# A change to a kernel

A Trainium2 kernel in raw Bass. Each change is traced through the code before it is run; then its result is given, and at the end why.

## The inputs

From the reference program:

~~~python
kernel_name = 'mk_audio_tower_d1_tok_audfeat512_r4_ba0586'
~~~

The reference program's inputs, by name, type and shape:

~~~text
x: float32 [16, 8008, 1]
L0_tok_W: float32 [128, 64]
L0_tok_pos_embed: float32 [1, 250, 128]
L0_attn_A: float32 [2, 128, 16]
L0_attn_D_skip: float32 [2, 128]
L0_attn_WB: float32 [2, 128, 16]
L0_attn_bB: float32 [2, 16]
L0_attn_WC: float32 [2, 128, 16]
L0_attn_bC: float32 [2, 16]
L0_attn_Wdt: float32 [2, 128, 128]
L0_attn_bdt: float32 [2, 128]
L0_attn_Wlin: float32 [2, 128, 128]
L0_attn_blin: float32 [2, 128]
L0_attn_Wdec: float32 [128, 128]
L0_attn_bdec: float32 [128]
L0_ffn_Wr: float32 [128, 8]
L0_ffn_br: float32 [8]
L0_ffn_W1: float32 [8, 128, 512]
L0_ffn_b1: float32 [8, 512]
L0_ffn_W2: float32 [8, 512, 128]
L0_ffn_b2: float32 [8, 128]
~~~

## The kernel

This version passes the check below. Parts that the changes do not touch are left out, as marked.

~~~python
import numpy as np
import concourse.bass as bass
from concourse import mybir
from contextlib import ExitStack
SEQS, LENGTH, CHANNELS, STATES, LAYERS = 16, 249, 128, 16, 2
PATCH, STRIDE = 64, 32
EXPERTS, HIDDEN, TOP = 8, 512, 2
PER_TILE = 2
TOK = PER_TILE * LENGTH
TILES = SEQS // PER_TILE
TOKENS = SEQS * LENGTH
SLOTS = TILES * LAYERS
GROUPS = CHANNELS // (128 // STATES)
GCH = CHANNELS // GROUPS
BANK = 512
CHUNK = 125
CHUNKS = 4
# ... lines 18 to 21 left out
BLOCKS = (TOKENS * TOP) // 128 + EXPERTS
# ... lines 23 to 29 left out
def audio_tower(nc, x_rows, w_tok, pos, a_cols, w_dt, w_b, w_c, w_lin, w_dec, vecs, w_r, b_r, w_up, w_down,
# ... lines 31 to 34 left out
    ALU, ACT, AX = mybir.AluOpType, mybir.ActivationFunctionType, mybir.AxisListType
    with ExitStack() as ctx:
        def sb(name, shape, dt=f32):
            return ctx.enter_context(nc.sbuf_tensor(name, shape, dt))
        def sem(name):
            return ctx.enter_context(nc.semaphore(name))
        rows = sb("rows", [PATCH, SEQS, LENGTH])
        wtok = sb("wtok", [PATCH, CHANNELS])
        pos2 = sb("pos2", [128, PER_TILE, LENGTH])
        acol = sb("acol", [128, LAYERS, GROUPS])
        wdt = sb("wdt", [128, LAYERS, 128])
        wb16 = sb("wb16", [128, LAYERS, STATES])
        wc16 = sb("wc16", [128, LAYERS, STATES])
        wb = sb("wb", [128, LAYERS, STATES, GCH])
        wc = sb("wc", [128, LAYERS, STATES, GCH])
        wlin = sb("wlin", [128, LAYERS, 128])
        wdec = sb("wdec", [128, 128])
        NV = 14
        vec = sb("vec", [128, NV])
        bdt, bbr, bcr, dsk, bln = (lambda l, k=k: vec[:, 2 * k + l:2 * k + l + 1] for k in range(5))
        bdec, epsc, zero, one = (vec[:, 10 + k:11 + k] for k in range(4))
        spread_in = sb("spread_in", [128, 8, 128])
        spreadr = sb("spreadr", [128, 8, 128], f32r)
        gath = sb("gath", [128, 4, 32])
        mean_w = sb("mean_w", [128, 128])
        ident = sb("ident", [128, 128])
        wr = sb("wr", [128, EXPERTS])
# ... lines 62 to 65 left out
        before_in = sb("before_in", [CHUNK, CHUNK])
        beforeb = sb("beforeb", [CHUNK, CHUNK], bf16)
# ... lines 68 to 76 left out
        hT = sb("hT", [128, TILES * TOK])
        Y = [sb(f"Y{l}", [128, TOK]) for l in range(LAYERS)]
# ... lines 79 to 86 left out
        cen_w = sb("cen_w", [128, 128])
        dskip = sb("dskip", [128, LAYERS, 128])
        act_y = sb("act_y", [128, TOK])
        lin1 = sb("lin1", [128, TOK])
# ... lines 91 to 93 left out
        dx = sb("dx", [128, TOK])
        dt_hi, dt_lo, dx_hi, dx_lo = (sb(n, [128, TOK], f32r) for n in ("dt_hi", "dt_lo", "dx_hi", "dx_lo"))
        cen = sb("cen", [128, TOK])
        sq = sb("sq", [128, TOK])
        rstd = sb("rstd", [128, TOK])
        h_s = sb("h_s", [128, CHUNKS * CHUNK])
        rcen = sb("rcen", [128, TOK])
        rsq = sb("rsq", [128, TOK])
        rrstd = sb("rrstd", [128, TOK])
        xn = sb("xn", [128, CHUNKS * CHUNK])
# ... lines 104 to 111 left out
        taken = sb("taken", E3, bf16)
        fill = sb("fill", [128, EXPERTS])
# ... lines 114 to 119 left out
        htok = sb("htok", [CHUNK, TILES, CHUNKS * CHANNELS])
# ... lines 121 to 124 left out
        tab = sb("tab", [128, 3])
        table = sb("table", [1, 2, BLOCKS], i32)
# ... lines 127 to 130 left out
        def lay(store, at, n, parts=128):
# ... lines 132 to 138 left out
        psum = ctx.enter_context(nc.psum_tensor("psum", [128, 8 * BANK], f32))
        def bank(k, n=TOK, p=128):
            return psum[0:p, k * BANK:k * BANK + n]
        def up_out(b, f):
            at = (2 * b + f // 2) * BANK + 128 * (f % 2)
# ... lines 144 to 149 stand in the diff
        hc_done, nsum_done = sem("hc_done"), sem("nsum_done")
        diag_done, abs_done, zexp_done, zlog_done = (sem(n) for n in ("diag_done", "abs_done", "zexp_done", "zlog_done"))
        relu_done, lin_done, linb_done = sem("relu_done"), sem("lin_done"), sem("linb_done")
        dec_done, resid_done = sem("dec_done"), sem("resid_done")
        tok_done, h_done, cenm_done, cen_done = sem("tok_done"), sem("h_done"), sem("cenm_done"), sem("cen_done")
        sq_done, var_done, ln_done, rstd_done, y0_done = (sem(n) for n in ("sq_done", "var_done", "ln_done", "rstd_done", "y0_done"))
        wdt_done, z_done, dt_done, dx_done = (sem(n) for n in ("wdt_done", "z_done", "dt_done", "dx_done"))
        hi_done, dtlo_done, dxlo_done, s_in = sem("hi_done"), sem("dtlo_done"), sem("dxlo_done"), sem("s_in")
        wb_done, b_ready, wc_done, c_ready = (sem(n) for n in ("wb_done", "b_ready", "wc_done", "c_ready"))
# ... lines 159 to 162 left out
        r_filled = sem("r_filled")
        r_pick, r_sum, r_moved = (sem("r_" + n) for n in ("pick", "sum", "moved"))
        scattered, spare_in, pad_set, padded = (sem(n) for n in ("scattered", "spare_in", "pad_set", "padded"))
        t_step, t_cols, t_rows, t_ready = (sem(n) for n in ("t_step", "t_cols", "t_rows", "t_ready"))
# ... lines 167 to 171 left out
        yb_in = [sem(f"yb_in{b}") for b in range(4)]
        half_sum, summed = sem("half_sum"), sem("summed")
        out_done = sem("out_done")
# ... lines 175 to 197 stand in the diff
            return (i % 4) * 4 + i // 4
        def scatter_half(h, layer):
            return 1 - parity_of(h, layer)
        def tile_of(tensor, t):
# ... lines 202 to 229 stand in the diff
            sp.dma_start(down_all[:], w_down).then_inc(moe_in, 16)
            sp.wait_ge(pad_set, 2)
            for k in range(BLOCKS - FEWEST):
# ... lines 233 to 236 left out
            def place_split(x, par):
                first_hi, second_hi, lo_x = ((2 * x + 1, 2 * x + 2, x + 1) if isinstance(x, int) else
                                             (sp.snap(2 * x + 1), sp.snap(2 * x + 2), sp.snap(x + 1)))
                for n, (S, hi, lo, lo_done) in enumerate(((S_dt, dt_hi, dt_lo, dtlo_done), (S_dx, dx_hi, dx_lo, dxlo_done))):
                    sp.wait_ge(hi_done, (first_hi, second_hi)[n])
                    sp.dma_start(S[par][0:64, 0, :].bitcast(f32), hi[0:64, :].bitcast(f32)).then_inc(s_in, 16)
                    sp.dma_start(S[par][64:128, 1, :].bitcast(f32), hi[64:128, :].bitcast(f32)).then_inc(s_in, 16)
                    sp.wait_ge(lo_done, lo_x)
# ... lines 245 to 251 stand in the diff
            sp.wait_ge(pad_set, 3)
            for e in range(EXPERTS):
                end = sp.value_load(ends[0:1, e:e + 1], min_val=0, max_val=SPARE - 128)
# ... lines 255 to 286 left out
        def _(pool):
# ... lines 288 to 295 left out
            def scatter(t, j, k):
                if j == 0 and k == 0:
# ... lines 298 to 300 left out
                    if not isinstance(t, int):
                        nc.gpsimd.tensor_tensor(held[:], ident[0:1, 0:1], ident[0:1, 0:1], ALU.mult)
# ... lines 303 to 310 stand in the diff
                    pool.wait_ge(scan_done, 16 * h + i + 1)
                    if not (early(h, 1) and i < 8):
                        pool.wait_ge(nsum_done, 4 * h + i // 4 - 1)
                    nc.gpsimd.tensor_tensor(hc[i % 8][:], state[i % 4][:], C[par][:], ALU.mult).then_inc(hc_done, 1)
                    if project and i == at["dt_lo"]:
                        low_dt(project[0])
                    if route[2] is not None and i in at["scatters"]:
                        scatter(route[2], scatter_half(h, layer), at["scatters"].index(i))
# ... lines 319 to 341 left out
                for b in range(2):
                    store_rows(b, turns[b], turns[b + 1], nth)
# ... lines 344 to 350 stand in the diff
                    act.wait_ge(dt_done, x)
                nc.scalar.activation(zpre[:], bank(PRE), ACT.Identity, bias=bdt(layer)).then_inc(z_done, 1)
            def z_abs(x):
                act.wait_ge(z_done, x + 1)
                nc.scalar.activation(zexp[:], zpre[:], ACT.Abs).then_inc(abs_done, 1)
            def z_exp(x):
                act.wait_ge(abs_done, x + 1)
                nc.scalar.activation(zexp[:], zexp[:], ACT.Exp, scale=-1.0).then_inc(zexp_done, 1)
            def z_log(x):
                act.wait_ge(zexp_done, x + 1)
                nc.scalar.activation(zexp[:], zexp[:], ACT.Ln, bias=one).then_inc(zlog_done, 1)
            def b_rows(x, par, layer):
                act.wait_ge(wb_done, x + 1)
                if not early(x, 2):
                    act.wait_ge(b_done, 16 * (x - 1))
                nc.scalar.activation(B[par][:], bank(PRE), ACT.Identity, bias=bbr(layer)).then_inc(b_ready, 1)
            def c_rows(x, par, layer):
                act.wait_ge(wc_done, x + 1)
                if not early(x, 2):
                    act.wait_ge(hc_done, 16 * (x - 1))
                nc.scalar.activation(C[par][:], bank(PRE), ACT.Identity, bias=bcr(layer)).then_inc(c_ready, 1)
            def high_dt(x):
                act.wait_ge(dt_done, x + 1)
                if not early(x, 1):
                    act.wait_ge(s_in, 128 * x)
                if not early(x, 2):
                    act.wait_ge(exp_done, 16 * (x - 1))
                    act.wait_ge(b_done, 16 * (x - 1))
                nc.scalar.copy(dt_hi[:], dt[:]).then_inc(hi_done, 1)
# ... lines 380 to 413 stand in the diff
                    act.wait_ge(r_xn, t)
                nc.scalar.copy(rcen[:], bank(k)).then_inc(r_cen, 1)
# ... lines 416 to 418 left out
            def route_log(t, k=POST):
                act.wait_ge(r_var, t + 1)
                nc.scalar.activation(rrstd[:], bank(k), ACT.Ln, bias=epsc).then_inc(r_ln, 1)
            def route_rstd(t):
                act.wait_ge(r_ln, t + 1)
                nc.scalar.activation(rrstd[:], rrstd[:], ACT.Exp, scale=-0.5).then_inc(r_rstd, 1)
# ... lines 425 to 457 stand in the diff
                    if not (early(h, 1) and i < 4):
                        act.wait_ge(scan_done, 16 * h + i - 3)
# ... lines 460 to 497 left out
                    if project:
# ... lines 499 to 511 left out
                        if i == at["dt_hi"]:
                            high_dt(x)
# ... lines 514 to 534 stand in the diff
            def relus(b, n):
                act.wait_ge(up_done, n)
                for f in (0, 1):
                    ins = nc.scalar.activation(hid[b][:, f, :], up_out(b, f), ACT.Relu,
                                               bias=up_w[b][:, HIDDEN + f:HIDDEN + f + 1])
# ... lines 540 to 564 left out
            with act.Fori(0, TILES) as t:
# ... lines 566 to 570 left out
                act.dma_start(tile[:, 3 * CHUNK:TOK, :].rearrange("a p d -> p (a d)"),
                              yb[0:CHUNK_TOK[3], bass.ds(t, 1), 0, 3, :].rearrange("p t d -> p (t d)")).then_inc(out_done, 16)
# ... lines 573 to 579 stand in the diff
            nc.vector.memset(padding[:, CHANNELS:ROW].bitcast(i32), NOWHERE).then_inc(pad_set, 1)
# ... lines 581 to 590 stand in the diff
                for wide, narrow in ((wb, wb16), (wc, wc16)):
                    nc.vector.tensor_copy(wide[:, l, :, :],
                                          narrow[:, l, :].unsqueeze(2).to_broadcast([128, STATES, GCH])).then_inc(consts, 1)
            def normal(t, h):
# ... lines 595 to 616 left out
            def route_norm(t):
                dve.wait_ge(r_rstd, t + 1)
# ... lines 619 to 632 stand in the diff
                elif n == 2:
                    nv.tensor_tensor(prob[:], prob[:], over_experts(small_k[:]), ALU.subtract).then_inc(r_shift, 1)
# ... lines 635 to 658 left out
                elif n == 18:
                    if not early(t, 1):
                        dve.wait_ge(r_prefix, t)
# ... lines 662 to 671 stand in the diff
                elif n == 21:
                    dve.wait_ge(r_pick, t + 1)
                    for choice in range(TOP):
                        ins = nv.tensor_reduce(seat_f[:, choice, :], (pick, same)[choice][:], AX.X, ALU.add)
# ... lines 676 to 689 left out
            STEPS = 18
            normal(0, None)
# ... lines 692 to 699 stand in the diff
                    nc.vector.tensor_tensor(bank(DX + i % 3), bank(DX + i % 3), B[par][:], ALU.mult).then_inc(b_done, 1)
                def chain(ops, t, i, half):
                    for n, where in ops.items():
                        if where == i + half / 2:
                            route_op(t, n)
                dve.wait_ge(b_ready, h + 1)
                drive(0)
                for i in range(GROUPS):
                    if i + 1 < GROUPS:
                        drive(i + 1)
                    if route[1] is not None:
                        chain(at["r_chain"], route[1], i, 0)
                    if route[3] is not None:
                        chain(at["r_seat_chain"], route[3], i, 0)
                    dve.wait_ge(exp_done, 16 * h + i + 1)
                    dve.wait_ge(b_done, 16 * h + i + 1)
                    if not (early(h, 1) and i < 4):
                        dve.wait_ge(hc_done, 16 * h + i - 3)
                    nc.vector.tensor_tensor_scan(state[i % 4][:], decay[i % 4][:].rearrange("p b t -> p (b t)"),
                                                 bank(DX + i % 3), 0.0, ALU.mult, ALU.add).then_inc(scan_done, 1)
                    if embed is not None and i == at["normal"]:
                        normal(embed, h)
                    if project:
                        x, l, _ = project
                        if i == at["dt"]:
                            step(x)
                        if i == at["dx"]:
                            step_times_y(x, l)
                        if i == at["dx_lo"]:
                            low_dx(x)
                    if route[1] is not None:
                        if i == at["r_xn"]:
                            route_norm(route[1])
                        chain(at["r_chain"], route[1], i, 1)
                    if route[3] is not None:
# ... lines 735 to 748 stand in the diff
                ins.then_inc(t_step, 1)
# ... lines 750 to 767 left out
            link(nc.vector.tensor_tensor(tab[:, 2:3], tab[:, 2:3], spare, ALU.mult))
            link(nc.vector.tensor_tensor(tab[:, 0:1], tab[:, 0:1], tab[:, 2:3], ALU.add))
            link(nc.vector.tensor_tensor(tmp, here, expert, ALU.mult))
            nc.vector.tensor_reduce(tab[:, 1:2], tmp, AX.X, ALU.add).then_inc(t_cols, 1)
            dve.wait_ge(t_rows, 1)
            nc.vector.tensor_copy(table[:].rearrange("a c m -> a (c m)"), bank(4, 2 * BLOCKS, 1)).then_inc(t_ready, 1)
            dve.wait_ge(moe_in, 32)
            dve.wait_ge(t_ready, 1)
            def copy_down(e, b):
                nc.vector.tensor_copy(down_w[b][:], down_all[:, bass.ds(e, 1), :].rearrange("p e n -> p (e n)")).then_inc(down_copied, 1)
# ... lines 778 to 780 left out
            def relus(b, n):
                dve.wait_ge(up_done, n)
                for f in (2, 3):
                    ins = nc.vector.tensor_scalar(hid[b][:, f, :], up_out(b, f),
# ... lines 785 to 817 left out
            def combine(t, fetched, q):
                dve.wait_ge(yb_in[q], fetched)
                for choice in range(TOP):
                    if choice:
                        dve.wait_ge(half_sum, t + 1)
                    for k in range(CHUNKS):
# ... lines 824 to 826 left out
                        ins = nc.vector.scalar_tensor_tensor(
# ... lines 828 to 831 left out
            with dve.Fori(0, TILES // 4) as j:
                for q in range(4):
# ... lines 834 to 855 stand in the diff
                if layer == 0:
                    pe.wait_ge(y0_done, ready)
                else:
                    pe.wait_ge(linb_done, ready)
                if not early(x, 1):
                    pe.wait_ge(c_ready, x)
                if embed is not None:
                    pe.wait_ge(ln_done, embed + 1)
                nc.tensor.matmul(bank(PRE), wdt[:, layer, :], Y[layer][:], start=True, stop=True).then_inc(wdt_done, 1)
# ... lines 865 to 868 left out
            def project_c(x, layer):
# ... lines 870 to 886 stand in the diff
                for quad in range(4):
                    ins = nc.tensor.matmul(psum[32 * quad:32 * quad + 32, NSUM * BANK:NSUM * BANK + TOK],
                                           dskip[:, layer, 32 * quad:32 * quad + 32], Y[layer][:], start=True, stop=False)
                ins.then_inc(diag_done, 1)
            def sum_states(h, k):
                pe.wait_ge(hc_done, 16 * h + 4 * k + 4)
                for i in range(4 * k, 4 * k + 4):
                    quad = group(i) // 4
# ... lines 895 to 946 stand in the diff
                    g = group(i)
                    if not (early(h, 1) and i < 2):
# ... lines 949 to 957 left out
                    if i == at["diag"]:
                        skip_term(h, layer)
# ... lines 960 to 966 stand in the diff
                        sum_states(h, i // 4 - 1)
# ... lines 968 to 985 stand in the diff
                            variance(embed)
# ... lines 987 to 1015 stand in the diff
                                       ident[0:BLOCKS, 0:BLOCKS], start=True, stop=True)
            ins.then_inc(t_rows, 1)
            def turn_x(q, nth, m):
                pe.wait_ge(xg_in[q], 16 * nth)
                nc.tensor.transpose(bank(6 + q % 2, 128), xg[q][:, 0:CHANNELS], ident[:]).then_inc(turned, 1)
            def up(b, m):
                pe.wait_ge(xT_ready, m + 1)
                pe.wait_ge(up_copied, m + 1)
                for f in range(FCH):
                    ins = nc.tensor.matmul(up_out(b, f),
# ... lines 1026 to 1057 left out
    at = lambda n: g["L0_attn_" + n]
# ... lines 1059 to 1063 left out
    spread = np.zeros((128, 8, 128), np.float32)
    gather = np.zeros((128, 4, 32), np.float32)
# ... lines 1066 to 1069 left out
    before = np.triu(np.ones((CHUNK, CHUNK), np.float32), 1)
# ... lines 1071 to 1100 left out
~~~

## The check

Each version is built for the chip and then run in the instruction-level simulator with its race detector on. The run must end, and the outputs must be finite and agree with the reference within bounds. A version can fail by a data race, a semaphore race, a deadlock, NaN or inf, wrong values, a read of memory that it has not written, or a refusal by the build. The simulator fills memory that was never written with NaN and refuses most reads of bytes that still belong to an earlier tile.

## Change 1, to the kernel above

~~~diff
--- before.py
+++ after.py
@@ -144,6 +144,7 @@
             return psum[:, at:at + 128]
         DT, DX, NSUM, POST, PRE = 0, 2, 5, 6, 7
         param_in, tok_in, moe_in = sem("param_in"), sem("tok_in"), sem("moe_in")
+        embed_in, centre_set = sem("embed_in"), sem("centre_set")
         consts = sem("consts")
         rep_dt, rep_dx = sem("rep_dt"), sem("rep_dx")
         exp_done, b_done, scan_done = sem("exp_done"), sem("b_done"), sem("scan_done")
@@ -175,23 +176,23 @@
         block = ctx.enter_context(nc.Block())
         def run_slots(engine, slot):
             def pair(t, a, b, c):
-                slot(2 * t - 1, layer=0, after=(t - 2, 1), project=(2 * t, 1, 2 * t - 2), late=False, embed=t + 1 if a else None,
+                slot(2 * t - 1, layer=0, after=(t - 2, 1), project=(2 * t, 1, 2 * t - 2), embed=t + 1 if a else None,
                      route=(t - 2, None, t - 3 if b else None, t - 3 if b else None))
                 if c:
-                    slot(2 * t, layer=1, after=(t, 0), project=(2 * t + 1, 0, t + 2), late=False, embed=None,
+                    slot(2 * t, layer=1, after=(t, 0), project=(2 * t + 1, 0, t + 2), embed=None,
                          route=(None, t - 2, t - 3 if b else None, None))
-            slot(0, layer=0, after=None, project=(1, 0, 2), late=True, embed=1)
-            slot(1, layer=0, after=(0, 0), project=(2, 1, 1), late=True, embed=2)
-            slot(2, layer=1, after=(1, 0), project=(3, 0, 3), late=False, embed=None)
+            slot(0, layer=0, after=None, project=(1, 0, 2), embed=1)
+            slot(1, layer=0, after=(0, 0), project=(2, 1, 1), embed=2)
+            slot(2, layer=1, after=(1, 0), project=(3, 0, 3), embed=None)
             pair(2, True, False, True)
             with engine.Fori(3, TILES - 1) as t:
                 pair(t, True, True, True)
             pair(TILES - 1, False, True, False)
             h = 2 * TILES - 2
-            slot(h, layer=1, after=(TILES - 1, 0), project=(h + 1, 1, h), late=True, embed=None,
+            slot(h, layer=1, after=(TILES - 1, 0), project=(h + 1, 1, h), embed=None,
                  route=(None, TILES - 3, TILES - 4, None))
-            slot(h + 1, layer=1, after=(TILES - 2, 1), project=None, late=False, embed=None,
-                 route=(TILES - 2, None, TILES - 3, TILES - 3))
+            slot(h + 1, layer=1, after=(TILES - 2, 1), project=None, embed=None,
+                 route=(TILES - 2, TILES - 2, TILES - 3, TILES - 3))
         def parity_of(h, layer):
             return h % 2 if isinstance(h, int) else 1 - layer
         def group(i):
@@ -202,28 +203,42 @@
             return tensor[:, bass.ds(t * TOK, TOK)]
         def early(x, n):
             return isinstance(x, int) and x < n
-        def place(late, seating):
-            at = dict(wdt=0, z=1, abs=2, wb=3, exp=3, b=4, ln=4, dt=5, wc=5, c=6, dt_hi=6, dx=6, dt_lo=7, dx_hi=8, dx_lo=9,
-                      sum3=2, relu=4, diag=6, lin=8, lin_b=9, dec=10, resid=12,
-                      tok=9, h=10, cenm=12, cen=13, sq=13, var=14, lnv=14, rstd=15, normal=15)
-            at.update(r_cenm=13, r_cen=14, r_sq=15,
-                      r_var=1, r_ln=2, r_rstd=3, r_xn=4, r_logit=5, r_pexp=7, r_trh=9, r_htok=10, r_trx=10, r_staged=12,
-                      r_prefix=0,
-                      r_chain={**{n: 5.5 + n / 2 for n in range(3)}, **{n: 7.5 + (n - 3) / 2 for n in range(3, 19)}},
+        def place(h, layer):
+            h = h if isinstance(h, int) else None
+            first, second, before_last, last = (h == k for k in (0, 1, SLOTS - 2, SLOTS - 1))
+            def project(o):
+                return dict(wdt=o, z=o + 1, abs=o + 2, wb=o + 3, exp=o + 3, b=o + 4, ln=o + 4, dt=o + 5, wc=o + 6, c=o + 7,
+                            dx=o + 6, dt_hi=o + 7, dt_lo=o + 8, dx_hi=o + 9, dx_lo=o + 10)
+            at = dict(sum3=3, relu=4, diag=7, lin=8, lin_b=9, dec=11, resid=12,
+                      tok=9, h=10, cenm=12, cen=13, sq=13, var=15, lnv=15, rstd=15, normal=15,
+                      r_cenm=14, r_cen=14, r_sq=15, r_var=1, r_ln=2, r_rstd=3, r_xn=3, r_logit=6, r_pexp=9, r_trh=10, r_htok=11,
+                      r_trx=13, r_staged=14, r_prefix=0,
+                      r_chain={**{n: 5.5 + n / 2 for n in range(3)}, **{n: 8 + (n - 3) / 2 for n in range(3, 19)}},
                       r_seat_chain={n: 1.5 + (n - 19) / 2 for n in range(19, 24)},
-                      scatters=(6, 8, 10, 12) if seating else (0, 3, 6, 9))
-            if late:
-                at.update(wdt=10, z=11, wb=11, abs=12, b=12, wc=12, exp=13, ln=14, c=14, dt=15, dx=15, dt_hi=15, dt_lo=15,
-                          dx_hi=15, dx_lo=15, r_trh=3, r_htok=4, r_trx=5, r_staged=9, scatters=(0, 2, 4, 6),
-                          tok=0, h=1, cenm=2, cen=3, sq=4, var=5, lnv=6, rstd=7, normal=8)
+                      scatters=(5, 7, 9, 11) if layer == 0 else (0, 2, 4, 6), **project(layer))
+            if first:
+                at.update(diag=0, tok=None, h=None, cenm=None, cen=None, sq=None, var=None, lnv=None, rstd=None, normal=0,
+                          **project(3))
+            if second or before_last:
+                at.update(sum3=2, relu=3, diag=5, lin=5, lin_b=6, wdt=7, z=8, abs=9, wb=9, exp=10, b=11, ln=11, dt=10, wc=12,
+                          c=13, dx=11, dt_hi=13, dx_hi=14, dt_lo=12, dx_lo=13,
+                          tok=0, h=1, cenm=3, cen=4, sq=4, var=6, lnv=6, rstd=7, normal=6,
+                          r_trh=0, r_htok=1, r_trx=14, r_staged=15, r_logit=8, r_pexp=11,
+                          r_chain={**{n: 7 + n / 2 for n in range(3)}, **{n: 10 + (n - 3) // 3 * 0.5 * 2 for n in range(3, 19)}})
+            if last:
+                at.update(sum3=2, relu=3, diag=5, lin=5, lin_b=6, dec=7, resid=8, r_cenm=9, r_cen=10, r_sq=11, r_var=12, r_ln=13,
+                          r_rstd=14, r_xn=14, r_trh=11, r_htok=12, r_logit=None, r_pexp=None, r_trx=None, r_staged=None,
+                          r_chain={}, scatters=(5, 7, 9, 11))
             return at
-        PARAM_DMAS = 19
-        CONSTS = 2 + 4 + 1 + 2 * LAYERS + LAYERS + 5
+        PARAM_DMAS = 15
+        CONSTS = 4 + 3 + 3 + LAYERS * 3
         @block.sync
         def _(sp):
-            for dst, src in ((wtok[:], w_tok), (wdt[:], w_dt), (wb16[:], w_b), (wc16[:], w_c), (vec[:], vecs),
-                             (acol[:], a_cols), (pos2[:, 0, :], pos), (pos2[:, 1, :], pos), (spread_in[:], spread),
-                             (gath[:], gather), (wlin[:], w_lin), (wdec[:], w_dec), (ident[:], eye), (before_in[:], before),
+            for dst, src in ((wtok[:], w_tok), (ident[:], eye), (pos2[:, 0, :], pos), (pos2[:, 1, :], pos)):
+                sp.dma_start(dst, src).then_inc(embed_in, 16)
+            for dst, src in ((wdt[:], w_dt), (vec[:], vecs), (wb16[:], w_b), (wc16[:], w_c),
+                             (acol[:], a_cols), (spread_in[:], spread),
+                             (gath[:], gather), (wlin[:], w_lin), (wdec[:], w_dec), (before_in[:], before),
                              (wr[:], w_r), (brr[:], b_r), (sml[:], small), (plc[:, 0, :], places[:, 0, :]), (plc[:, 1, :], places[:, 1, :])):
                 sp.dma_start(dst, src).then_inc(param_in, 16)
             sp.dma_start(up_all[:], w_up).then_inc(moe_in, 16)
@@ -245,7 +260,7 @@
                     sp.dma_start(S[par][64:128, 0, :].bitcast(f32), lo[0:64, :].bitcast(f32)).then_inc(s_in, 16)
                     sp.dma_start(S[par][0:64, 1, :].bitcast(f32), lo[64:128, :].bitcast(f32)).then_inc(s_in, 16)
             place_split(0, 0)
-            def slot(h, layer, after, project, late, embed, route=(None,) * 4):
+            def slot(h, layer, after, project, embed, route=(None,) * 4):
                 if project:
                     place_split(project[0], 1 - parity_of(h, layer))
             run_slots(sp, slot)
@@ -303,8 +318,8 @@
                 n = CHUNK_TOK[k]
                 nc.gpsimd.indirect_dma_start(out=queue, out_offset=bass.IndirectOffsetOnAxis(ap=seats[0:n, j, k:k + 1], axis=0),
                                              in_=staged[0:n, j, k, :], in_offset=None).then_inc(scattered, 16)
-            def slot(h, layer, after, project, late, embed, route=(None,) * 4):
-                at = place(late, route[3] is not None)
+            def slot(h, layer, after, project, embed, route=(None,) * 4):
+                at = place(h, layer)
                 par = parity_of(h, layer)
                 pool.wait_ge(c_ready, h + 1)
                 for i in range(GROUPS):
@@ -344,7 +359,6 @@
         @block.scalar
         def _(act):
             nc.scalar.preload_act_table_set("natural_log_exp_and_others")
-            act.wait_ge(param_in, 16 * PARAM_DMAS)
             def z_rows(x, layer):
                 act.wait_ge(wdt_done, x + 1)
                 if not early(x, 1):
@@ -380,34 +394,34 @@
             def high_dx(x):
                 act.wait_ge(dx_done, x + 1)
                 nc.scalar.copy(dx_hi[:], dx[:]).then_inc(hi_done, 1)
-            def h_rows(t):
+            def h_rows(t, k=PRE):
                 act.wait_ge(tok_done, t + 1)
-                nc.scalar.copy(tile_of(hT, t), bank(PRE)).then_inc(h_done, 1)
-            def centred(t):
+                nc.scalar.copy(tile_of(hT, t), bank(k)).then_inc(h_done, 1)
+            def centred(t, k=PRE):
                 act.wait_ge(cenm_done, t + 1)
                 if not early(t, 1):
                     act.wait_ge(y0_done, t)
-                nc.scalar.copy(cen[:], bank(PRE)).then_inc(cen_done, 1)
+                nc.scalar.copy(cen[:], bank(k)).then_inc(cen_done, 1)
             def squared(t):
                 act.wait_ge(cen_done, t + 1)
                 nc.scalar.activation(sq[:], cen[:], ACT.Square).then_inc(sq_done, 1)
-            def log_variance(t):
+            def log_variance(t, k=PRE):
                 act.wait_ge(var_done, t + 1)
-                nc.scalar.activation(rstd[:], bank(PRE), ACT.Ln, bias=epsc).then_inc(ln_done, 1)
+                nc.scalar.activation(rstd[:], bank(k), ACT.Ln, bias=epsc).then_inc(ln_done, 1)
             def inverse_std(t):
                 act.wait_ge(ln_done, t + 1)
                 nc.scalar.activation(rstd[:], rstd[:], ACT.Exp, scale=-0.5).then_inc(rstd_done, 1)
             def relu(h):
                 act.wait_ge(nsum_done, 4 * h + 4)
                 nc.scalar.activation(act_y[:], bank(NSUM), ACT.Relu).then_inc(relu_done, 1)
-            def lin_bias(h, layer):
+            def lin_bias(h, layer, k=POST):
                 act.wait_ge(lin_done, h + 1)
-                nc.scalar.activation((Y[1], lin1)[layer][:], bank(POST), ACT.Identity, bias=bln(layer)).then_inc(linb_done, 1)
-            def residual(t):
+                nc.scalar.activation((Y[1], lin1)[layer][:], bank(k), ACT.Identity, bias=bln(layer)).then_inc(linb_done, 1)
+            def residual(t, k=POST):
                 act.wait_ge(dec_done, t + 1)
                 if not early(t, 1):
                     act.wait_ge(r_trh, t)
-                nc.scalar.activation(h_s[:, 0:TOK], bank(POST), ACT.Identity, bias=bdec).then_inc(resid_done, 1)
+                nc.scalar.activation(h_s[:, 0:TOK], bank(k), ACT.Identity, bias=bdec).then_inc(resid_done, 1)
             def route_centred(t, k=POST):
                 act.wait_ge(r_cenm, t + 1)
                 if not early(t, 1):
@@ -425,33 +439,37 @@
             def route_exp(t):
                 act.wait_ge(r_shift, t + 1)
                 nc.scalar.activation(prob[:], prob[:], ACT.Exp).then_inc(r_pexp, 1)
-            def route_htok(t):
+            def route_htok(t, k=PRE):
                 act.wait_ge(r_trh, t + 1)
-                nc.scalar.copy(htok[:, bass.ds(t, 1), :].rearrange("p t n -> p (t n)"), bank(PRE, 512, CHUNK)).then_inc(r_htok, 1)
-            def route_staged(t):
+                nc.scalar.copy(htok[:, bass.ds(t, 1), :].rearrange("p t n -> p (t n)"), bank(k, 512, CHUNK)).then_inc(r_htok, 1)
+            def route_staged(t, at=PRE):
                 act.wait_ge(r_trx, t + 1)
                 if not early(t, 1):
                     act.wait_ge(scattered, 128 * t)
                 for j in range(TOP):
                     nc.scalar.copy(staged[:, j, :, 0:CHANNELS],
-                                   bank(PRE, 512, CHUNK).rearrange("p (k d) -> p k d", k=CHUNKS)).then_inc(r_staged, 1)
-            def prepare(x, par, layer):
-                z_rows(x, layer)
-                b_rows(x, par, layer)
-                z_abs(x)
-                c_rows(x, par, layer)
-                z_exp(x)
-                z_log(x)
-                high_dt(x)
-                high_dx(x)
+                                   bank(at, 512, CHUNK).rearrange("p (k d) -> p k d", k=CHUNKS)).then_inc(r_staged, 1)
             h_rows(0)
+            h_rows(1, POST)
             centred(0)
             squared(0)
+            act.wait_ge(param_in, 16 * PARAM_DMAS)
             log_variance(0)
             inverse_std(0)
-            prepare(0, 0, 0)
-            def slot(h, layer, after, project, late, embed, route=(None,) * 4):
-                at = place(late, route[3] is not None)
+            z_rows(0, 0)
+            centred(1, POST)
+            squared(1)
+            b_rows(0, 0, 0)
+            z_abs(0)
+            z_exp(0)
+            z_log(0)
+            c_rows(0, 0, 0)
+            high_dt(0)
+            high_dx(0)
+            log_variance(1, POST)
+            inverse_std(1)
+            def slot(h, layer, after, project, embed, route=(None,) * 4):
+                at = place(h, layer)
                 par = parity_of(h, layer)
                 for i in range(GROUPS):
                     act.wait_ge(rep_dt, 16 * h + i + 1)
@@ -514,21 +532,18 @@
                         if i == at["dx_hi"]:
                             high_dx(x)
             run_slots(act, slot)
-            route_log(TILES - 2)
-            route_rstd(TILES - 2)
             relu(SLOTS - 1)
             route_exp(TILES - 2)
-            route_htok(TILES - 2)
+            lin_bias(SLOTS - 1, 1, k=0)
             route_staged(TILES - 2)
-            lin_bias(SLOTS - 1, 1)
-            residual(TILES - 1)
-            route_centred(TILES - 1)
+            residual(TILES - 1, k=1)
+            route_centred(TILES - 1, k=0)
             route_squared(TILES - 1)
-            route_log(TILES - 1)
+            route_log(TILES - 1, k=1)
             route_rstd(TILES - 1)
+            route_htok(TILES - 1, k=3)
             route_exp(TILES - 1)
-            route_htok(TILES - 1)
-            route_staged(TILES - 1)
+            route_staged(TILES - 1, at=4)
             def copy_x(b, n, first=False):
                 act.wait_ge(turned, n)
                 nc.scalar.copy(xT[b][:], bank(6 + b, 128)).then_inc(xT_ready, 1)
@@ -573,7 +588,7 @@
             act.wait_ge(out_done, 16 * 2 * TILES)
         @block.vector
         def _(dve):
-            nc.vector.memset(mean_w[:], 1.0 / CHANNELS).then_inc(consts, 1)
+            nc.vector.memset(mean_w[:], 1.0 / CHANNELS).then_inc(centre_set, 1)
             for k in range(4):
                 nc.vector.memset(decay[k][:, :, 0:1], 0.0).then_inc(consts, 1)
             nc.vector.memset(padding[:, 0:CHANNELS], 0.0).then_inc(pad_set, 1)
@@ -581,10 +596,11 @@
             nc.vector.memset(h_s[:, TOK:CHUNKS * CHUNK], 0.0).then_inc(consts, 1)
             nc.vector.memset(xn[:, TOK:CHUNKS * CHUNK], 0.0).then_inc(consts, 1)
             nc.vector.memset(onesb[:], 1.0).then_inc(consts, 1)
+            dve.wait_ge(embed_in, 16 * 4)
+            nc.vector.tensor_scalar(cen_w[:], ident[:], 1.0 / CHANNELS, None, ALU.subtract).then_inc(centre_set, 1)
             dve.wait_ge(param_in, 16 * PARAM_DMAS)
             nc.vector.tensor_copy(beforeb[:], before_in[:]).then_inc(consts, 1)
             nc.vector.tensor_copy(fill[:], region).then_inc(consts, 1)
-            nc.vector.tensor_scalar(cen_w[:], ident[:], 1.0 / CHANNELS, None, ALU.subtract).then_inc(consts, 1)
             nc.vector.tensor_copy(spreadr[:], spread_in[:]).then_inc(consts, 1)
             for l in range(LAYERS):
                 nc.vector.tensor_scalar(dskip[:, l, :], ident[:], dsk(l), None, ALU.mult).then_inc(consts, 1)
@@ -619,14 +635,14 @@
                 if not early(t, 1):
                     dve.wait_ge(r_trx, t)
                 nc.vector.tensor_tensor(xn[:, 0:TOK], rcen[:], rrstd[:], ALU.mult).then_inc(r_xn, 1)
-            def route_op(t, n):
+            def route_op(t, n, logits_in=POST, counts_in=POST):
                 if n in LINKED:
                     dve.wait_ge(r_step, t * STEPS + LINKED[n])
                 nv, fo = nc.vector, over_chunks(first_of[0:CHUNK, :])
                 j, of = (0, prob) if n < 11 else (1, left)
                 if n == 0:
                     dve.wait_ge(r_logit, t + 1)
-                    lg = bank(POST, CHUNKS * EXPERTS, CHUNK).rearrange("p (k e) -> p k e", k=CHUNKS)
+                    lg = bank(logits_in, CHUNKS * EXPERTS, CHUNK).rearrange("p (k e) -> p k e", k=CHUNKS)
                     nv.tensor_tensor(prob[:], lg, over_chunks(brr[0:CHUNK, :]), ALU.add).then_inc(r_step, 1)
                 elif n == 1:
                     nv.tensor_reduce(small_k[:], prob[:], AX.X, ALU.max).then_inc(r_step, 1)
@@ -662,10 +678,10 @@
                     nv.tensor_tensor(taken[:], same[:], over_experts(valid), ALU.mult).then_inc(r_mask, 1)
                 elif n == 19:
                     dve.wait_ge(r_prefix, t + 1)
-                    rank = bank(POST, CHUNKS * EXPERTS, CHUNK).rearrange("p (k e) -> p k e", k=CHUNKS)
+                    rank = bank(counts_in, CHUNKS * EXPERTS, CHUNK).rearrange("p (k e) -> p k e", k=CHUNKS)
                     nv.tensor_tensor(seat[:], rank, over_chunks(fill[0:CHUNK, :]), ALU.add).then_inc(r_step, 1)
                 elif n == 20:
-                    nv.tensor_tensor(fill[:], fill[:], psum[:, POST * BANK + 64:POST * BANK + 64 + EXPERTS], ALU.add).then_inc(r_filled, 1)
+                    nv.tensor_tensor(fill[:], fill[:], bank(counts_in, 64 + EXPERTS)[:, 64:], ALU.add).then_inc(r_filled, 1)
                     for choice in range(TOP):
                         ins = nv.tensor_tensor((pick, same)[choice][:], hot[choice][:], seat[:], ALU.mult)
                     ins.then_inc(r_pick, 1)
@@ -692,8 +708,8 @@
             step(0)
             step_times_y(0, 0)
             low_dx(0)
-            def slot(h, layer, after, project, late, embed, route=(None,) * 4):
-                at = place(late, route[3] is not None)
+            def slot(h, layer, after, project, embed, route=(None,) * 4):
+                at = place(h, layer)
                 par = parity_of(h, layer)
                 def drive(i):
                     dve.wait_ge(rep_dx, 16 * h + i + 1)
@@ -735,14 +751,12 @@
                         chain(at["r_seat_chain"], route[3], i, 1)
             run_slots(dve, slot)
             for n in range(19):
-                if n == 0:
-                    route_norm(TILES - 2)
                 route_op(TILES - 2, n)
+            route_norm(TILES - 1)
             for n in range(19, OPS):
                 route_op(TILES - 2, n)
-            route_norm(TILES - 1)
             for n in range(OPS):
-                route_op(TILES - 1, n)
+                route_op(TILES - 1, n, logits_in=2, counts_in=0)
             count = [0]
             def link(ins):
                 count[0] += 1
@@ -834,22 +848,22 @@
                     combine(4 * j + q, 32 * j + 32, q)
         @block.tensor
         def _(pe):
-            pe.wait_ge(param_in, 16 * PARAM_DMAS)
-            pe.wait_ge(consts, CONSTS)
+            pe.wait_ge(embed_in, 16 * 4)
             pe.wait_ge(tok_in, 32)
-            def tokens(t, prepared):
+            pe.wait_ge(centre_set, 2)
+            def tokens(t, prepared, k=PRE):
                 if prepared is not None:
                     pe.wait_ge(c_ready, prepared)
-                nc.tensor.matmul(bank(PRE), wtok[:], rows[:].rearrange("p b t -> p (b t)")[:, bass.ds(t * TOK, TOK)],
+                nc.tensor.matmul(bank(k), wtok[:], rows[:].rearrange("p b t -> p (b t)")[:, bass.ds(t * TOK, TOK)],
                                  start=True, stop=False)
-                nc.tensor.matmul(bank(PRE), ident[:], pos2[:].rearrange("p b t -> p (b t)"), start=False,
+                nc.tensor.matmul(bank(k), ident[:], pos2[:].rearrange("p b t -> p (b t)"), start=False,
                                  stop=True).then_inc(tok_done, 1)
-            def centre(t):
+            def centre(t, k=PRE):
                 pe.wait_ge(h_done, t + 1)
-                nc.tensor.matmul(bank(PRE), cen_w[:], tile_of(hT, t), start=True, stop=True).then_inc(cenm_done, 1)
-            def variance(t):
+                nc.tensor.matmul(bank(k), cen_w[:], tile_of(hT, t), start=True, stop=True).then_inc(cenm_done, 1)
+            def variance(t, k=PRE):
                 pe.wait_ge(sq_done, t + 1)
-                nc.tensor.matmul(bank(PRE), mean_w[:], sq[:], start=True, stop=True).then_inc(var_done, 1)
+                nc.tensor.matmul(bank(k), mean_w[:], sq[:], start=True, stop=True).then_inc(var_done, 1)
             def project_dt(x, layer, ready, embed=None, staged_tiles=None):
                 if staged_tiles is not None and not early(staged_tiles, 1):
                     pe.wait_ge(r_staged, 2 * staged_tiles)
@@ -870,17 +884,17 @@
                 pe.wait_ge(b_ready, x + 1)
                 nc.tensor.matmul(bank(PRE), wc[:, layer, :, :].rearrange("p n j -> p (n j)"), Y[layer][:],
                                  start=True, stop=True).then_inc(wc_done, 1)
-            def linear(h, layer, route=(None, None)):
+            def linear(h, layer, logits_of=None, counts_of=None, k=POST):
                 pe.wait_ge(relu_done, h + 1)
-                if route[1] is not None:
-                    pe.wait_ge(r_shift, route[1] + 1)
-                if route[0] is not None and not early(route[0], 1):
-                    pe.wait_ge(r_seats, route[0])
-                nc.tensor.matmul(bank(POST), wlin[:, layer, :], act_y[:], start=True, stop=True).then_inc(lin_done, 1)
-            def decode(h, t):
+                if logits_of is not None:
+                    pe.wait_ge(r_shift, logits_of + 1)
+                if counts_of is not None:
+                    pe.wait_ge(r_filled, counts_of + 1)
+                nc.tensor.matmul(bank(k), wlin[:, layer, :], act_y[:], start=True, stop=True).then_inc(lin_done, 1)
+            def decode(h, t, k=POST):
                 pe.wait_ge(linb_done, h + 1)
-                nc.tensor.matmul(bank(POST), wdec[:], lin1[:], start=True, stop=False)
-                nc.tensor.matmul(bank(POST), ident[:], tile_of(hT, t), start=False, stop=True).then_inc(dec_done, 1)
+                nc.tensor.matmul(bank(k), wdec[:], lin1[:], start=True, stop=False)
+                nc.tensor.matmul(bank(k), ident[:], tile_of(hT, t), start=False, stop=True).then_inc(dec_done, 1)
             def skip_term(h, layer):
                 if not early(h, 1):
                     pe.wait_ge(relu_done, h)
@@ -895,52 +909,60 @@
                     ins = nc.tensor.matmul(psum[32 * quad:32 * quad + 32, NSUM * BANK:NSUM * BANK + TOK],
                                            gath[:, group(i) % 4, :], hc[i % 8][:], start=False, stop=(k == 3))
                 ins.then_inc(nsum_done, 1)
-            def route_centre(t):
+            def route_centre(t, k=POST):
                 pe.wait_ge(resid_done, t + 1)
-                nc.tensor.matmul(bank(POST), cen_w[:], h_s[:, 0:TOK], start=True, stop=True).then_inc(r_cenm, 1)
-            def route_variance(t):
+                nc.tensor.matmul(bank(k), cen_w[:], h_s[:, 0:TOK], start=True, stop=True).then_inc(r_cenm, 1)
+            def route_variance(t, k=POST):
                 pe.wait_ge(r_sq, t + 1)
-                nc.tensor.matmul(bank(POST), mean_w[:], rsq[:], start=True, stop=True).then_inc(r_var, 1)
-            def route_logits(t):
+                nc.tensor.matmul(bank(k), mean_w[:], rsq[:], start=True, stop=True).then_inc(r_var, 1)
+            def route_logits(t, k=POST, free=None):
                 pe.wait_ge(r_xn, t + 1)
-                for k in range(CHUNKS):
-                    ins = nc.tensor.matmul(psum[0:CHUNK, POST * BANK + EXPERTS * k:POST * BANK + EXPERTS * (k + 1)],
-                                           xn[:, CHUNK * k:CHUNK * (k + 1)], wr[:], start=True, stop=True)
+                if free is not None:
+                    pe.wait_ge(linb_done, free)
+                for c in range(CHUNKS):
+                    ins = nc.tensor.matmul(psum[0:CHUNK, k * BANK + EXPERTS * c:k * BANK + EXPERTS * (c + 1)],
+                                           xn[:, CHUNK * c:CHUNK * (c + 1)], wr[:], start=True, stop=True)
                 ins.then_inc(r_logit, 1)
-            def route_turn_h(t, prepared=None):
+            def turn_chunks(of, k):
+                for c in range(CHUNKS):
+                    ins = nc.tensor.transpose(psum[0:CHUNK, k * BANK + 128 * c:k * BANK + 128 * (c + 1)],
+                                              of[:, CHUNK * c:CHUNK * (c + 1)], ident[:])
+                return ins
+            def route_turn_h(t, prepared=None, k=PRE):
                 if prepared is not None:
                     pe.wait_ge(c_ready, prepared)
-                for k in range(CHUNKS):
-                    ins = nc.tensor.transpose(psum[0:CHUNK, PRE * BANK + 128 * k:PRE * BANK + 128 * (k + 1)],
-                                              h_s[:, CHUNK * k:CHUNK * (k + 1)], ident[:])
-                ins.then_inc(r_trh, 1)
-            def route_turn_x(t):
+                turn_chunks(h_s, k).then_inc(r_trh, 1)
+            def route_turn_x(t, prepared=None, k=PRE):
                 pe.wait_ge(r_xn, t + 1)
                 pe.wait_ge(r_htok, t + 1)
-                for k in range(CHUNKS):
-                    ins = nc.tensor.transpose(psum[0:CHUNK, PRE * BANK + 128 * k:PRE * BANK + 128 * (k + 1)],
-                                              xn[:, CHUNK * k:CHUNK * (k + 1)], ident[:])
-                ins.then_inc(r_trx, 1)
-            def route_prefix(t):
+                if prepared is not None:
+                    pe.wait_ge(c_ready, prepared)
+                turn_chunks(xn, k).then_inc(r_trx, 1)
+            def route_prefix(t, k=POST):
                 pe.wait_ge(r_mask, t + 1)
-                at0 = POST * BANK
-                for k in range(CHUNKS):
-                    dst = psum[0:CHUNK, at0 + EXPERTS * k:at0 + EXPERTS * (k + 1)]
-                    for q in range(k):
+                at0 = k * BANK
+                for c in range(CHUNKS):
+                    dst = psum[0:CHUNK, at0 + EXPERTS * c:at0 + EXPERTS * (c + 1)]
+                    for q in range(c):
                         nc.tensor.matmul(dst, onesb[:, 0:CHUNK], taken[:, q, :], start=(q == 0), stop=False)
-                    nc.tensor.matmul(dst, beforeb[:], taken[:, k, :], start=(k == 0), stop=True)
+                    nc.tensor.matmul(dst, beforeb[:], taken[:, c, :], start=(c == 0), stop=True)
                 for q in range(CHUNKS):
                     ins = nc.tensor.matmul(psum[:, at0 + 64:at0 + 64 + EXPERTS], onesb[:], taken[:, q, :], start=(q == 0),
                                            stop=(q == CHUNKS - 1))
                 ins.then_inc(r_prefix, 1)
             tokens(0, None)
+            tokens(1, None, POST)
             centre(0)
+            centre(1, POST)
             variance(0)
+            pe.wait_ge(param_in, 16 * PARAM_DMAS)
+            pe.wait_ge(consts, CONSTS)
             project_dt(0, 0, 1)
             project_b(0, 0)
+            variance(1, POST)
             project_c(0, 0)
-            def slot(h, layer, after, project, late, embed, route=(None,) * 4):
-                at = place(late, route[3] is not None)
+            def slot(h, layer, after, project, embed, route=(None,) * 4):
+                at = place(h, layer)
                 par = parity_of(h, layer)
                 pe.wait_ge(s_in, 128 * (h + 1))
                 for i in range(GROUPS):
@@ -960,7 +982,7 @@
                     if after:
                         t, l = after
                         if i == at["lin"]:
-                            linear(h - 1, l, route)
+                            linear(h - 1, l, route[1] if (at["r_logit"] or GROUPS) < i else None, route[3])
                         if i == at["dec"] and l == 1:
                             decode(h - 1, t)
                     if i in (7, 11, 15):
@@ -968,18 +990,20 @@
                     if route[0] is not None and i == at["r_cenm"]:
                         route_centre(route[0])
                     if route[1] is not None:
-                        for name, job in (("r_var", route_variance), ("r_logit", route_logits), ("r_trh", route_turn_h),
-                                          ("r_trx", route_turn_x)):
-                            if i == at[name]:
-                                if job is route_turn_h:
-                                    job(route[1], h + 1 if late else h + 2)
-                                else:
-                                    job(route[1])
+                        t = route[1]
+                        if i == at["r_var"]:
+                            route_variance(t)
+                        if i == at["r_logit"]:
+                            route_logits(t, free=h if isinstance(h, int) and h == SLOTS - 2 else None)
+                        if i == at["r_trh"]:
+                            route_turn_h(t, (h + 1 if i < at["wdt"] else h + 2) if project else None)
+                        if i == at["r_trx"]:
+                            route_turn_x(t, h + 2)
                     if route[3] is not None and i == at["r_prefix"]:
                         route_prefix(route[3])
                     if embed is not None:
                         if i == at["tok"]:
-                            tokens(embed, (h + 1 if late else h + 2))
+                            tokens(embed, (h + 1 if at["tok"] < at["wdt"] else h + 2))
                         if i == at["cenm"]:
                             centre(embed)
                         if i == at["var"]:
@@ -987,29 +1011,27 @@
                     if project:
                         x, l, ready = project
                         if i == at["wdt"]:
-                            project_dt(x, l, ready, embed if late else None,
-                                       route[1] + 1 if late and route[1] is not None else route[0])
+                            if route[1] is not None and at["r_htok"] < i:
+                                pe.wait_ge(r_htok, route[1] + 1)
+                            project_dt(x, l, ready, embed if embed is not None and at["lnv"] is not None and at["lnv"] < i else None,
+                                       route[0])
                         if i == at["wb"]:
                             project_b(x, l)
                         if i == at["wc"]:
                             project_c(x, l)
             run_slots(pe, slot)
-            route_variance(TILES - 2)
+            route_logits(TILES - 2)
+            route_turn_x(TILES - 2)
             sum_states(SLOTS - 1, 3)
-            route_logits(TILES - 2)
-            route_turn_h(TILES - 2)
-            route_turn_x(TILES - 2)
+            linear(SLOTS - 1, 1, k=0)
+            decode(SLOTS - 1, TILES - 1, k=1)
+            route_centre(TILES - 1, k=0)
             route_prefix(TILES - 2)
-            pe.wait_ge(r_seats, TILES - 1)
-            linear(SLOTS - 1, 1)
-            decode(SLOTS - 1, TILES - 1)
-            route_centre(TILES - 1)
-            route_variance(TILES - 1)
-            route_logits(TILES - 1)
-            pe.wait_ge(r_staged, 2 * TILES - 2)
-            route_turn_h(TILES - 1)
-            route_turn_x(TILES - 1)
-            route_prefix(TILES - 1)
+            route_variance(TILES - 1, k=1)
+            route_logits(TILES - 1, k=2)
+            route_turn_h(TILES - 1, k=3)
+            route_turn_x(TILES - 1, k=4)
+            route_prefix(TILES - 1, k=0)
             pe.wait_ge(t_cols, 1)
             for c in range(2):
                 ins = nc.tensor.matmul(psum[0:1, 4 * BANK + c * BLOCKS:4 * BANK + (c + 1) * BLOCKS], tab[0:BLOCKS, c:c + 1],
~~~

### Trace

1. The diff, in order.
 - New semaphores `embed_in` and `centre_set`.
 - `run_slots` drops `late`; the last slot gets `route[1] = TILES - 2`.
 - `place(h, layer)` has new step tables for slots 0, 1, 14, 15 and the steady ones.
 - `PARAM_DMAS` goes 19 to 15 and `CONSTS` to a new sum; the loads are split.
 - ACT: bank arguments, a new prologue (tile 1 in POST), and a new tail using banks 0, 1, 3, 4.
 - DVE: `mean_w` and `cen_w` count on `centre_set`; `route_op` takes banks; new tail order.
 - PE: an earlier prologue, `r_filled` replaces `r_seats` in `linear`, new waits in the turns, and a tail on banks 0 to 4 with the `r_seats` and `r_staged` waits removed.

2. Counts. `embed_in` has four DMAs, awaited as 64. The second list is wdt, vec, wb16, wc16, acol, spread_in, gath, wlin, wdec, before_in, wr, brr, sml, plc, plc: 15. `CONSTS` = 4+3+3+6 = 16. The increments are decay 4; h_s, xn, onesb 3; beforeb, fill, spreadr 3; and per layer dskip, wb, wc, 6. They agree.

3. Does the prologue read anything early? PE waits `embed_in` 64, `tok_in` 32 and `centre_set` 2, then reads wtok, ident, pos2, rows, cen_w and mean_w, all covered. ACT's first reader of vec is `log_variance(0)`, after `param_in` 240. Closed.

4. Can the two embedded tiles collide? `centred(1, POST)` waits `cenm_done` 2 and `y0_done` 1, so `normal(0)` has read `cen`. `squared(1)` overwrites `sq` after `log_variance(0)` awaited `var_done` 1. `log_variance(1)` overwrites `rstd` behind that `y0_done` wait. PE's `variance(1, POST)` waits `sq_done` 2, reached after `z_rows(0)`, which needs only `wdt_done` 1. No cycle is seen.

5. Slot 0. Tile-1 embedding is done, so its entries are None and match no `i`. DVE calls `normal(1, 0)` at i=0; PE puts `skip_term(0)` at i=0, after `project_c(0)`. `project_dt` at i=3 waits `y0_done` 2. The waits inside `normal` are left out; the printed schedule supplies what it needs.

6. Slot 1. PRE goes: tokens at 0 (`c_ready` 2), h 1, centre 3, cen 4, variance 6, ln 6, then wdt 7 behind `ln_done` 3, because lnv 6 < 7. Linear at 5 gives `linb_done` 1 at 6. DVE's `step` at 10 precedes ACT's log at 11. ACT at i=11 needs `scan_done` 16h+8, and DVE has issued scans through i=10. This closes.

7. Middle trip, t=4: slots 7 and 8. In slot 8, logits go to POST at 6, DVE's op 0 sits at 5.5 and `r_shift` at 6.5, and `linear` at 8 waits that. Op 3 at i=8 needs the ACT exp at 9: `scan_done` 16h+6 is required and DVE has 16h+8. In slot 7, prefix(1) writes POST at i=0, op 19 reads at 1.5 and op 20 at 2. `linear` at 8 waits `r_filled` 2, incremented by op 20. PRE was staged at slot 6 i=14 for tile 1, and slot 7 waits `r_staged` 4, two for each of tiles 0 and 1. Closed.

8. Slot 14. `route_turn_h(5)` at 0 waits `c_ready` 15; wdt at 7 waits `r_htok` 6. Linear at 5 overwrites the variance in POST behind `relu_done` 14, which ACT reaches at i=3 after its log at 2. Logits at 8 wait `linb_done` 14. Op 3 at 10 needs the exp at ACT's i=11: `scan_done` 16h+8 against the 16h+10 already issued. No deadlock.

9. Slot 15. `linear` waits `r_filled` 6, from op 20 at i=2. Decode 7, resid 8, centre 9, variance 12, log 13, rstd 14, norm 14. Turn h at 11 overwrites PRE, whose last reader is `route_staged(5)` at ACT's slot 14, i=15. PE's later waits on ACT products order that, ACT being strict FIFO in the Trainium skill's "TensorE: Matmul & The Clock Gate". Fine.

10. Tail, banks 0 to 3. `linear(k=0)` waits `relu_done` 16, after all the decay exps. `route_centre(7, k=0)` waits `resid_done` 8, past `lin_bias`. `route_variance(k=1)` waits `r_sq` 8, past `residual`. `route_logits(k=2)` waits `r_xn` 8, on DVE after every scan, which also frees banks 3 and 4. `route_prefix(k=0)` comes after `r_sq` 8. DVE reads `logits_in=2, counts_in=0`, which match. `bank(0, 72)[:, 64:]` is the same eight columns as before, in the new bank.

11. Tail, bank 4. PE runs `route_turn_x(TILES - 1, k=4)`, writing columns 0..511 of partitions 0..124. ACT then reads them in `route_staged(TILES - 1, at=4)`, twice, after `act.wait_ge(scattered, 128 * t)` = 896. Who writes bank 4 next? PE: `route_prefix(7, k=0)`, `pe.wait_ge(t_cols, 1)`, then matmuls to `psum[0:1, 4 * BANK + c * BLOCKS:...]`. BLOCKS = 7968 // 128 + 8 = 70, so columns 0..139 of partition 0, inside what ACT reads.

12. Does a wait on PE cover ACT's read? `route_prefix` waits `r_mask` 8 from op 18. `t_cols` comes from DVE after `route_op(7, 0..23)` and the link chain. What DVE needs from ACT is `route_rstd(7)` and `route_exp(7)`; ACT issues both before `route_staged(7)`, so their increments say nothing about it. Even if the omitted seat operations wait for tile 6's scatters, that is the 896 which merely lets ACT's copies start. The old tail read bank 7 here, so the table's use of bank 4 met no reader. The removed `r_staged` wait was for tile 6 and PRE, and nothing replaces it for bank 4. Some lines of the table chain and of ops 22 and 23 are left out; no printed line awaits `r_staged` 16 before the matmuls.

13. Consequence. ACT waits for tile 6's scatters and then copies 500 columns twice, while DVE may finish tile 7's routing and the table columns. PE may then overwrite staged data, and DVE's `nc.vector.tensor_copy(table...)` reads the same bank with only `t_rows` before it. The Trainium skill's "PSUM — Partial Sum Buffer" says two engines in one bank and quadrant at once raise a collision, reads against reads included.

14. Weighing. The schedule tables and counts close, and no cycle was found. The unordered pair in bank 4, ACT's staging read of tile 7 against PE's table-row write, stands on the printed lines. A race report should come before any wrong value. The remaining doubt is an omitted wait in the table chain.

Verdict before the run: it fails with a data race (chance of passing: 12 in 100).

### Result

The version failed with a data race.

~~~text
PsumBankConflict: PSUM bank conflict (core 0): PE WRITE(psum) and the earlier Activation READ(psum) both use PSUM bank 4, partitions 0-31, and nothing orders them: the earlier instruction is Activation instruction #528 and engine PE is only synchronized with Activation instructions through #526.
Prior Instruction I-2390 : ACT TensorCopy out=[dt.float32@staged_set+516:[[1032, 125], [129, 4], [1, 128]]] in=[dt.float32@psum_set+2048:[[4096, 125], [1, 512]]]  update:S[r_staged]++1
Current Instruction I-6390 :  PE Matmult wait:S[t_cols]>=1 out=[dt.float32@psum_set+2048:[[4096, 1], [1, 70]]] in=[dt.float32@ident_set:[[128, 70], [1, 70]], dt.float32@tab_set:[[3, 70], [1, 1]]] start_tensor_calc=True stop_tensor_calc=True tile_size=(128, 32) tile_position=(0, 0) 
~~~

## Trying a fix

Steps 11 to 13 found this fault: Activation #528 is the staging copy from bank 4, and PE, released by `t_cols`, knows Activation only through #526. PE must await `r_staged` at 2 * TILES = 16, covering both copies, before the table matmuls.

~~~diff
--- before.py
+++ after.py
@@ -1033,4 +1033,5 @@
             route_turn_x(TILES - 1, k=4)
             route_prefix(TILES - 1, k=0)
+            pe.wait_ge(r_staged, 2 * TILES)
             pe.wait_ge(t_cols, 1)
             for c in range(2):
~~~

Two increments for each of eight tiles make 16, so the wait covers both reads of bank 4, and the DVE read behind `t_rows` follows them too. The copies need `r_trx` 8, which PE issues earlier, and `scattered` 896 from tile 6, which needs nothing from the table, so no cycle is seen. The remaining risk is a fault in the expert phase, whose lines are partly left out and which reuses banks 0 to 7. Chance of passing: 87 in 100.

The patched version passed the check.

The run confirms that with `r_staged` at 16 awaited the check is clean; it tried no chip. The wait cures the fault and gives up an overlap: PE's table matmuls now also wait for ACT's copies. "PE must await `r_staged`" is too strong: the table's write and DVE's read could move to `NSUM`, whose last printed reader, `relu(SLOTS - 1)`, PE has already awaited in `linear(SLOTS - 1, 1, k=0)`. Any expert-phase use of bank 5 is in left-out lines. "reuses banks 0 to 7" guessed at left-out lines for banks 4 and 5.

## Why change 1 failed

The deciding rule, from the Trainium skill's "PSUM — Partial Sum Buffer": different engines on one bank and quadrant need ordering. Before the change the staging read PRE, bank 7, so the table's bank was separate. By that page a chip can be harmed: an overlap raises `PSUM_COLLISION` and corrupts reads, and an early PE write also replaces data still to be staged (not run).

The trace in hindsight. The forecast before the first run was right, and by the real cause. Steps 11 and 12 decided it.

Step 13 is false where it says ACT "copies 500 columns twice": `bank(at, 512, CHUNK)` reads 512 columns, as step 11 counted.

Step 5 leaned on the omitted waits inside `normal`, and step 12 on omitted lines of the table chain and late route operations; the message settles the latter. The further pair in step 13, DVE's table copy against ACT's read, is not named by the message; in the patched version DVE's `t_rows` wait puts its copy behind PE's matmuls, and so behind the staging copies.

To carry over. When a tail's work moves to another PSUM bank, find the bank's users before and after it on every engine, even in unchanged lines. Check that a later user on another engine waits for the completion of the moved reader, or of a later compute instruction of the reader's in-order engine; the completion of an earlier one is not enough.
